# A change to a kernel

A Trainium2 kernel in raw Bass. Each change is traced through the code before it is run; then its result is given, and at the end why.

## The inputs

From the reference program:

~~~python
kernel_name = 'mk_decoder_postln_d1_seqx_r4_6a3bc6'
~~~

The reference program's inputs, by name, type and shape:

~~~text
x: float32 [64, 128, 256]
ctx_1024: float32 [64, 128, 256]
L0_attn_Wq: float32 [256, 256]
L0_attn_Wk: float32 [256, 256]
L0_attn_Wv: float32 [256, 256]
L0_attn_Wf: float32 [256, 256]
L0_attn_bf: float32 [256]
L0_attn_Wg: float32 [256, 256]
L0_attn_Wout: float32 [256, 256]
L0_attn_gamma: float32 [256]
L0_attn_beta: float32 [256]
L0_xattn_Wq: float32 [256, 256]
L0_xattn_bq: float32 [256]
L0_xattn_Wk: float32 [256, 256]
L0_xattn_bk: float32 [256]
L0_xattn_Wv: float32 [256, 256]
L0_xattn_bv: float32 [256]
L0_xattn_Wo: float32 [256, 256]
L0_xattn_bo: float32 [256]
L0_ffn_w_gate: float32 [768, 256]
L0_ffn_w_up: float32 [768, 256]
L0_ffn_w_down: float32 [256, 768]
~~~

## The kernel

This version passes the check below. Parts that the changes do not touch are left out, as marked.

~~~python
from contextlib import ExitStack
import concourse.bass as bass
from concourse import mybir
ALU = mybir.AluOpType
ACT = mybir.ActivationFunctionType
AX = mybir.AxisListType
F32 = mybir.dt.float32
F16 = mybir.dt.float16
BF16 = mybir.dt.bfloat16
I16 = mybir.dt.int16
U16 = mybir.dt.uint16
RMAX = bass.bass_isa.ReduceOp.max
P = 128
B, S, D = 64, 128, 256
# ... lines 15 to 18 left out
FF = 768
FC = FF // P
# ... lines 21 to 25 left out
QMAX = 32767.0
TINY = 1e-12
SIG_TOP = 65535.0 / 65536.0
class Chain:
    def __init__(self, eng, sem, start=0):
        self.eng, self.sem, self.start, self.n = eng, sem, start, 0
    def did(self, ins):
        ins.then_inc(self.sem, 1)
        self.n += 1
    def wait(self):
        self.eng.wait_ge(self.sem, self.start + self.n)
# ... lines 37 to 42 left out
def recurrence_block(nc, t, w, x_d, o_d):
# ... lines 44 to 46 left out
    NR = 4
# ... lines 48 to 56 left out
    with ExitStack() as ctx:
        def sb(name, shape, dt=F32):
            return ctx.enter_context(nc.sbuf_tensor(name, shape, dt))
        def sem(name):
            return ctx.enter_context(nc.semaphore(name))
        def bank(name):
            return ctx.enter_context(nc.psum_tensor(name, [P, 512], F32))
# ... lines 64 to 107 left out
        X = [bank(f"rec_x{i}") for i in range(4)]
        W = F + E
        WX, WU, WD = 4, 2 * FC * KC // 4, KC * FC // 4
        loaded = [sem(f"rec_loaded{i}") for i in range(2)]
        stored = [sem(f"rec_stored{i}") for i in range(2)]
# ... lines 113 to 132 left out
        with nc.Block() as block:
            @block.sync
            def _(sp):
# ... lines 136 to 140 left out
                def store(pair, slot):
                    sp.wait_ge(q["out_ready"], pair + 1)
                    sp.dma_start(o_d[bass.ds(2 * pair, 1)].rearrange("b t d -> (b t) d"), o[:, slot, 0:D]).then_inc(stored[slot], 16)
                    for chunk in range(NC):
                        sp.dma_start(o_d[bass.ds(2 * pair + 1, 1), rows(chunk)].rearrange("b t d -> (b t) d"),
                                     o[rows(place(1, chunk)), slot, D:]).then_inc(stored[slot], 16)
# ... lines 147 to 182 left out
            def _(pool):
                G = nc.gpsimd
# ... lines 185 to 240 left out
            def _(pe):
                T = nc.tensor
# ... lines 243 to 309 left out
                def across_half(n, part):
# ... lines 311 to 315 left out
                    for hd in range(part * HH, (part + 1) * HH):
                        for b in range(2):
                            at = slice(b * D + hd * HD, b * D + (hd + 1) * HD)
                            src, dst = halves[b], halves[1 - b]
# ... lines 320 to 322 left out
                def across_quarter(n, part):
# ... lines 324 to 326 left out
                    for hd in range(part * HH, (part + 1) * HH):
                        for b in range(2):
                            at = slice(b * D + hd * HD, b * D + (hd + 1) * HD)
                            for chunk in (0, 2):
                                src, dst = rows(place(b, chunk)), rows(place(b, chunk + 1))
# ... lines 332 to 334 left out
                def weights():
# ... lines 336 to 342 left out
                    up = [raw_ff[:, a, c_, kc * P:(kc + 1) * P] for kc in range(KC) for a in range(2) for c_ in range(FC)]
# ... lines 344 to 418 left out
            def _(act):
                A = nc.scalar
                A.preload_act_table_set("natural_log_exp_and_others")
                def turned(p):
                    act.wait_ge(q["x_made"], p + 1)
                    A.activation(xT.rearrange("p k n -> p (k n)"), F[0][:], ACT.Copy).then_inc(q["xT_ready"], 1)
                def step(p, s, before, front, back):
# ... lines 426 to 438 left out
                    for m in range(2):
                        A.activation(qm[:, s, :, m], F[1].rearrange("p (k n) -> p k n", k=KC), ACT.Copy,
                                     scale=parity[:, m:m + 1]).then_inc(q["q_ready"], 1)
# ... lines 442 to 444 left out
                    for k in range(NE):
                        act.wait_ge(q["e_made"], NE * p + k + 1)
                        for asks, r in USES[k]:
                            out = um[:, s, r] if asks else e[:, s, r]
                            A.activation(out, E[(s + k) % 2][:], ACT.Exp, bias=hidden[:, asks, r:r + 1] if r < NR else 0.0,
                                         scale=-1.0 if asks else 1.0).then_inc(q["e_ready"], 1)
                        if k == 1 and not (isinstance(p, int) and p == NP - 1):
                            turned(p + 1)
                def weights():
# ... lines 454 to 456 left out
                    for i in range(WU + WD):
                        high = t["w_uh"][:, i * 512:(i + 1) * 512] if i < WU else t["w_dh"][:, (i - WU) * 512:(i - WU + 1) * 512]
# ... lines 459 to 465 left out
            def _(dve):
# ... lines 467 to 532 left out
                            dve.sem_inc(qw["part"], 1)
                    chunks = su.rearrange("p (c n) -> p c n", c=2 * FC)
                    h.did(V.tensor_reduce(t["top_u"][:], chunks, AX.X, ALU.max))
# ... lines 536 to 547 left out
                def weights():
                    for i in range(WU + WD):
                        g = i if i < WU else i - WU
                        high, low = [t[n][:, g * 512:(g + 1) * 512] for n in (("w_uh", "w_ul") if i < WU else ("w_dh", "w_dl"))]
                        dve.wait_ge(qw["high"], i + 1)
                        V.tensor_tensor(low, W[(WX + i) % len(W)][:], high, ALU.subtract).then_inc(qw["split"], 1)
# ... lines 554 to 565 left out
                def split(p):
                    dve.wait_ge(q["h_ready"], p + 1)
                    wait_if(dve, q["e_made"], NE * p)
                    V.tensor_tensor(nlo[:], nl[:], nh[:], ALU.subtract).then_inc(q["n_ready"], 1)
                def weighted(n, s, part):
# ... lines 571 to 575 left out
                    src = e[:, s, 0:NR] if part == 0 else e[:, s, NR:]
# ... lines 577 to 640 left out
def attention_block(nc, t, x_d, ctx_d, o_d):
    NP = B // 2
    NR = 4
    with ExitStack() as ctx:
        def sb(name, shape, dt=F32):
            return ctx.enter_context(nc.sbuf_tensor(name, shape, dt))
        def sem(name):
            return ctx.enter_context(nc.semaphore(name))
        def bank(name):
            return ctx.enter_context(nc.psum_tensor(name, [P, 512], F32))
# ... lines 651 to 683 left out
        X = [bank(f"att_s{i}") for i in range(NR)]
# ... lines 685 to 710 left out
        with nc.Block() as block:
# ... lines 712 to 724 left out
            def _(pe):
                T = nc.tensor
# ... lines 727 to 867 left out
            def _(act):
                A = nc.scalar
# ... lines 870 to 878 left out
                def inverse(n):
# ... lines 880 to 885 left out
                    A.activation(rc[:], ld[:], ACT.Exp, scale=-1.0).then_inc(q["rc_ready"], 1)
                def context(p):
                    act.wait_ge(q["cT_made"], p + 1)
                    A.activation(flat(cT), F[1][:], ACT.Copy).then_inc(q["cT_ready"], 1)
                def step(p, s, before, front, attn, tail):
                    n0 = 2 * p - 2
                    if front:
                        act.wait_ge(q["xT_made"], p + 1)
                        A.activation(flat(xT), F[0][:], ACT.Copy).then_inc(q["xT_ready"], 1)
# ... lines 895 to 898 left out
                        for kc in range(KC):
                            A.activation(ogb[:, kc], F[2][:, kc * 2 * P:(kc + 1) * 2 * P], ACT.Identity,
                                         bias=t["beta"][:, kc:kc + 1], scale=t["gamma"][:, kc:kc + 1]).then_inc(q["ogb_ready"], 1)
                    if tail:
                        inverse(n0 - 1)
                    if attn:
                        act.wait_ge(q["x1T_made"], p)
                        A.activation(flat(x1T), F[0][:], ACT.Copy).then_inc(q["x1T_ready"], 1)
# ... lines 907 to 911 left out
                    if attn:
                        for kc in range(KC):
                            act.wait_ge(q["q_made"], 2 * p - 1 + kc)
                            for m in range(2):
                                A.activation(qm[:, kc, m], F[kc][:, 0:2 * P], ACT.Identity,
                                             bias=t["bq_half"][:, m, kc:kc + 1], scale=t["half"][:, m:m + 1]).then_inc(q["q_ready"], 1)
                    if front:
# ... lines 919 to 921 left out
                        A.activation(th[:], F[2][:], ACT.Tanh, scale=0.5).then_inc(q["th_ready"], 1)
# ... lines 923 to 931 left out
                act.wait_ge(qw["ready"], 1)
                steps(act, step)
            @block.vector
            def _(dve):
                V = nc.vector
                def constants():
# ... lines 938 to 943 left out
                    c.did(V.tensor_reduce(t["half"][:], own.rearrange("p (j m) -> p m j", m=2), AX.X, ALU.add))
# ... lines 945 to 949 left out
                    c.did(V.tensor_scalar(t["half"][:], t["half"][:], 1.0 / HD ** 0.5, None, ALU.mult))
# ... lines 951 to 957 left out
                    dve.sem_inc(qw["ready"], 1)
                def maxima(n):
# ... lines 960 to 962 left out
                    for j in range(NR):
# ... lines 964 to 966 left out
                        V.tensor_reduce(mneg[:, 4 * j:4 * j + 4], X[j].rearrange("p (h k) -> p h k", h=4),
                                        AX.X, ALU.max, negate=True).then_inc(q["s_taken"], 1)
# ... lines 969 to 973 left out
                def att(n):
                    dve.wait_ge(q["rc_ready"], n + 1)
                    V.tensor_tensor(attT.rearrange("p k n -> p (k n)"), NUM, rc[:], ALU.mult).then_inc(q["att_ready"], 1)
                def residual(n, s, b, pair):
# ... lines 978 to 980 left out
                    V.tensor_tensor(res2[:, b], BA[:, 0:D], x1b[:, s, b], ALU.add).then_inc(q["res2_ready"], 1)
                def stats2(n, b):
# ... lines 983 to 988 left out
                    V.tensor_scalar(mv_2[:, b, 1:2], mv_2[:, b, 1:2], EPS, None, ALU.add).then_inc(q["var_2"], 1)
                def apply2(n, b):
                    dve.wait_ge(q["rstd_2"], n + 1)
                    x2 = t["x2"][:, bass.ds(n, 1), :].rearrange("p a d -> p (a d)")
                    V.tensor_scalar(x2, res2[:, b], mv_2[:, b, 0:1], rs_2[:, b:b + 1], ALU.subtract, ALU.mult).then_inc(q["x2_ready"], 1)
                    dve.wait_ge(q["x2_ready"], n + 1)
                    V.tensor_reduce(t["x2_top"][:, bass.ds(n, 1)], x2, AX.X, ALU.max, apply_absolute_value=True)
                def stats(src, st, mv, var, chain, p):
# ... lines 997 to 1003 left out
                    V.tensor_scalar(mv[:, :, 1], mv[:, :, 1], EPS, None, ALU.add).then_inc(var, 1)
                def apply(src, mv, rs, rstd, out, ready, p):
                    dve.wait_ge(rstd, p + 1)
                    for b in range(2):
                        V.tensor_scalar(out[:, b], src[:, b], mv[:, b, 0:1], rs[:, b:b + 1],
                                        ALU.subtract, ALU.mult).then_inc(ready, 1)
                def stats_o(p, s, before):
                    dve.wait_ge(a_loaded[s], 48 * (before + 1))
# ... lines 1012 to 1019 left out
                def step(p, s, before, front, attn, tail):
# ... lines 1021 to 1031 left out
                    if front:
                        dve.wait_ge(q["th_ready"], p + 1)
                        V.scalar_tensor_tensor(sg[:], th[:], 1.0, F[2][:], ALU.add, ALU.mult).then_inc(q["sg_ready"], 1)
# ... lines 1035 to 1037 left out
                        V.tensor_tensor(yT.rearrange("p k n -> p (k n)"), sg[:], ogb.rearrange("p k n -> p (k n)"),
                                        ALU.mult).then_inc(q["y_ready"], 1)
# ... lines 1040 to 1047 left out
                    if front:
                        dve.wait_ge(q["wout_made"], p + 1)
                        wait_if(dve, q["x1_ready"], 2 * p)
                        V.tensor_tensor(res1.rearrange("p b d -> p (b d)"), xs[:, s].rearrange("p b d -> p (b d)"),
                                        F[2][:], ALU.add).then_inc(q["res1_ready"], 1)
# ... lines 1053 to 1068 left out
            def _(pool):
                G = nc.gpsimd
                def power(var, v, mv, rs, rstd):
                    pool.wait_ge(var, v)
                    G.tensor_tensor(rs, mv, t["half_pow"][:, 0:rs.shape[1]], ALU.pow).then_inc(rstd, 1)
                def step(p, s, before, front, attn, tail):
# ... lines 1075 to 1079 left out
                    if front:
                        power(q["var_1"], p + 1, mv_1[:, :, 1], rs_1[:], q["rstd_1"])
                        pool.wait_ge(q["x1_ready"], 2 * p + 2)
                        if tail:
                            pool.wait_ge(q["res2_ready"], n0)
                        G.tensor_tensor(x1b[:, s], x1[:], t["bo"][:].unsqueeze(1).to_broadcast([P, 2, D]),
                                        ALU.add).then_inc(q["x1b_ready"], 1)
                    if attn:
# ... lines 1088 to 1094 stand in the diff
    HC = FC // 2
    NG = 2 * NT
    W = HC * TOK
    I_MULT = 65536.0
    with ExitStack() as ctx:
        def sb(name, shape, dt=F32):
            return ctx.enter_context(nc.sbuf_tensor(name, shape, dt))
        def sem(name):
            return ctx.enter_context(nc.semaphore(name))
        top = sb("ff_top", [P, 2 * FC, NT])
        topg = sb("ff_topg", [P, NG])
        topr = sb("ff_topr", [P, 2 * FC])
        top1 = sb("ff_top1", [P, 2])
        topa = sb("ff_topa", [P, 2])
        sc = sb("ff_scales", [P, 16])
        cf = sb("ff_coef", [P, 2 * FC])
        peak = sb("ff_peak", [1, 1])
        ones_row = sb("ff_ones_row", [1, P])
        S_X, R_X, S_U, S_G, R_U, R_G, S_2, R_2, K_2, S_UO, R_O, K_O, K_Y, K_US = range(14)
        def one(i):
            return sc[:, i:i + 1]
# ... lines 1116 to 1119 left out
        whole = sb("ff_whole", [P, 2, 2, W], I16)
        with ExitStack() as c2:
            fixed_u = c2.enter_context(nc.sbuf_tensor("s2_other", [P, 2, W], U16))
        fixed_i = sb("s3_other", [P, 2, W], I16)
        src = sb("ff_in", [P, 2, W])
        ob = sb("ff_out", [P, 2, 2, W])
        with ExitStack() as c3:
            xq = c3.enter_context(nc.sbuf_tensor("ff_xq", [P, NT, 2, KC, TOK], F16))
        src2 = sb("ff_in2", [P, 2, W])
        srcs = (src, src2)
        whole4 = sb("s4_whole", [P, 2, 2, W], I16)
        hi = sb("s4_high", [P, 2, 2, W], F16)
        lo = sb("s4_low", [P, 2, 2, W], F16)
        y = sb("s4_y", [P, 2, BT * D])
        on = sb("s4_out", [P, 2, BT, D])
        st = sb("s4_st", [P, 2, BT, 6])
        mv = sb("s4_mv", [P, 2, BT, 2])
        rs = sb("s4_rs", [P, 2, BT])
# ... lines 1138 to 1149 stand in the diff
            return t[name][:, ((kc * 2 + a) * FC + c) * P:((kc * 2 + a) * FC + c + 1) * P]
        def chunk_products(T, bank_, a, c, tile, done):
            terms = [(wp, xp, kc) for kc in range(KC) for wp, xp in (("w_uh", 0), ("w_uh", 1), ("w_ul", 0))]
            for i, (wp, xp, kc) in enumerate(terms):
                m = T.matmul(bank_[:], weights(wp, kc, a, c), tile[:, xp, kc],
                             start=(i == 0), stop=(i == len(terms) - 1))
            m.then_inc(done, 1)
        def xq_tile(n):
            return xq[:, bass.ds(n, 1)].rearrange("p a h k n -> p (a h) k n")
        with nc.Block() as block:
            @block.sync
            def _(sp):
                for u in range(2):
# ... lines 1163 to 1168 stand in the diff
                def load(n, u, s):
                    sp.dma_start(srcs[u][:, s], part(g_d, n, s)).then_inc(loaded[u][s], 16)
# ... lines 1171 to 1180 stand in the diff
                        sp.wait_ge(stored[u][s], 16 * (NT // 2))
# ... lines 1182 to 1188 stand in the diff
                    for u in range(2):
                        for s in range(2):
                            sp.wait_ge(q["fixed"], 2 + 2 * (NT + 2 + 2 * j + u) + s + 1)
                            load(2 * j + u + 4, u, s)
                            store(u_d, NT + 2 + 2 * j + u, 2 * j + u + 2, u, s)
                for u in range(2):
                    for s in range(2):
                        sp.wait_ge(stored[u][s], 16 * (NT - 1))
                def fetch(p, n, u):
                    for s in range(2):
                        sp.wait_ge(q4["whole"], 2 * (p - 2) + s + 1)
                        sp.dma_start(ob[:, u, s], part(u_d, n, s)).then_inc(loaded4[u][s], 16)
                def give(p, n, u):
                    sp.wait_ge(q4["outs"], BT + BT * (p + 1))
                    sp.dma_start(out_d[bass.ds(n * BT, BT)].rearrange("b t d -> t b d"), on[:, u]).then_inc(stored4[u], 16)
# ... lines 1204 to 1208 left out
                with sp.Fori(0, NT // 2 - 3) as j:
# ... lines 1210 to 1212 left out
                for p in range(NT - 4, NT):
                    give(p, p - 2, p % 2)
                for u in range(2):
                    sp.wait_ge(stored4[u], 16 + 8 * NT)
            @block.scalar
# ... lines 1218 to 1223 stand in the diff
                def high(n, s):
                    act.wait_ge(q1["whole"], n + 1)
                    act.wait_ge(q1["turned"], 2 * n + 1)
                    A.activation(xh[:, s], xi[:, s], ACT.Copy).then_inc(q1["high"], 1)
                def keep(n):
                    for h in range(2):
# ... lines 1230 to 1280 stand in the diff
                    for s in range(2):
                        act.wait_ge(q4["whole"], 2 * p + s + 1)
                        act.wait_ge(q4["made"], 2 * p + 2)
                        A.activation(hi[:, u, s], whole4[:, u, s], ACT.Copy).then_inc(q4["high"], 1)
                def normed(p, u, before):
                    act.wait_ge(stored4[u], 16 * (before + 1))
                    act.wait_ge(q4["shift"], p + 1)
                    for b in range(BT):
                        A.activation(on[:, u, b], y[:, u, b * D:(b + 1) * D], ACT.Identity, bias=nb[:, u, b:b + 1],
                                     scale=rs[:, u, b:b + 1]).then_inc(q4["outs"], 1)
                high4(0, 0)
                high4(1, 1)
                with act.Fori(0, NT // 2 - 1) as j:
# ... lines 1294 to 1299 left out
            def _(pe):
                T = nc.tensor
                pe.sem_inc(q1["turned"], 4)
                pe.sem_inc(q4["made"], 4)
                def turn(n, s):
                    pe.wait_ge(q1["low"], n + 1)
                    for h, x in ((0, xh), (1, xl)):
                        pe.wait_ge(q1["kept"], 2 * n + h + 1)
                        for kc in range(KC):
                            for b in range(BT):
                                m = T.transpose(turnb[h][:, (kc * BT + b) * P:(kc * BT + b + 1) * P],
                                                x[:, s, b * D + kc * P:b * D + (kc + 1) * P], t["ident_h"][:])
                        m.then_inc(q1["turned"], 1)
# ... lines 1313 to 1321 stand in the diff
                T.matmul(banks[1][:, 0:1], ones_row[:], peak[:], start=True, stop=True).then_inc(q1["row"], 1)
                turn(0, 0)
                with pe.Fori(0, NT // 2 - 1) as j:
                    for u in range(2):
                        turn(2 * j + u + 1, (u + 1) % 2)
                        products(2 * j + u)
# ... lines 1328 to 1348 stand in the diff
                    for s in range(2):
                        for xp, ready, wps in ((hi, "high", ("w_dh", "w_dl")), (lo, "low", ("w_dh",))):
                            pe.wait_ge(q4[ready], 2 * p + s + 1)
                            pe.sem_inc(q["seen"], 1)
                            for b in range(BT):
                                out = banks[2 * u + b // 2][:, b % 2 * D:(b % 2 + 1) * D]
                                for k in range(HC):
                                    at = slice(k * TOK + b * S, k * TOK + (b + 1) * S)
                                    col = slice((s * HC + k) * D, (s * HC + k + 1) * D)
                                    for i, wp in enumerate(wps):
                                        m = T.matmul(out, xp[:, u, s, at], t[wp][:, col],
                                                     start=(s == 0 and xp is hi and b % 2 == 0 and k == 0 and i == 0),
                                                     stop=(s == 1 and xp is lo and k == HC - 1), skip_group_check=True)
                                if s == 1 and xp is lo and b % 2 == 1:
                                    m.then_inc(q4["made"], 1)
                with pe.Fori(0, NT // 2) as j:
                    for u in range(2):
                        down(2 * j + u, u)
            @block.gpsimd
# ... lines 1368 to 1385 stand in the diff
                    G.tensor_tensor(rs[:, u], mv[:, u, :, 1], t["half_pow"][:, 0:BT], ALU.pow).then_inc(q4["rstd"], 1)
                with pool.Fori(0, NT // 2) as j:
                    for u in range(2):
                        power(2 * j + u, u)
            @block.vector
            def _(dve):
                V = nc.vector
                v = Chain(dve, q["chain"])
                dve.sem_inc(q["maxed"], 4)
                dve.sem_inc(q4["summed"], 4)
                def all_parts(k):
                    v.wait()
                    dve.sem_inc(q["part"], 1)
                    dve.wait_ge(q["all"], k)
                v.did(V.memset(ones_row[:], 1.0))
                v.did(V.tensor_reduce(top1[:, 0:1], t["x2_top"][:], AX.X, ALU.max))
                v.wait()
                dve.sem_inc(q1["peak"], 1)
                dve.wait_ge(q1["row"], 1)
                v.did(V.tensor_reduce(peak[:], banks[0][0:1, 0:P], AX.X, ALU.max))
                v.wait()
                dve.sem_inc(q1["peak"], 1)
                dve.wait_ge(q1["row"], 2)
                v.did(V.tensor_scalar(one(S_X), banks[1][:, 0:1], 1.0 / QMAX, TINY, ALU.mult, ALU.max))
# ... lines 1410 to 1416 stand in the diff
                def rest(n, s):
# ... lines 1418 to 1432 stand in the diff
                rest(1, 1)
                with dve.Fori(0, (NT - 2) // 2) as j:
                    for u in range(2):
# ... lines 1436 to 1459 stand in the diff
                    V.tensor_tensor(ob[:, u, s], whole[:, u, s], other[:, s], ALU.mult).then_inc(q["prod"], 1)
                def largest(m, k, u, s):
# ... lines 1462 to 1471 stand in the diff
                    for s in range(2):
                        dve.wait_ge(q["rounded"], m * FC + (s + 1) * HC)
                        dve.wait_ge(stored[u][s], 16 * (stores + 1))
# ... lines 1475 to 1486 stand in the diff
                v.wait()
                v.did(V.reciprocal(one(R_2), one(S_2)))
                v.wait()
                v.did(V.tensor_scalar(one(K_2), one(R_2), one(S_G), 1.0 / I_MULT, ALU.mult, ALU.mult))
                v.wait()
                dve.sem_inc(q["ready"], 1)
                v.did(V.tensor_scalar(one(K_US), one(S_U), one(S_2), None, ALU.mult))
                for u in range(2):
                    sweep3(NT + u, u, u, NT // 2 - 1)
                with dve.Fori(0, NT // 2 - 1) as j:
                    for u in range(2):
# ... lines 1498 to 1504 stand in the diff
                v.wait()
                v.did(V.reciprocal(one(R_O), one(S_UO)))
                v.wait()
                v.did(V.tensor_scalar(one(K_O), one(K_US), one(R_O), None, ALU.mult))
                v.did(V.tensor_scalar(one(K_Y), one(S_UO), t["top_d"][:], None, ALU.mult))
                v.wait()
                PER = 2 * BT
                def integers4(u, s):
                    V.tensor_scalar(whole4[:, u, s], ob[:, u, s], one(K_O), None, ALU.mult).then_inc(q4["whole"], 1)
                def rest4(p, u):
                    for s in range(2):
                        dve.wait_ge(q4["high"], 2 * p + s + 1)
                        V.tensor_tensor(lo[:, u, s], whole4[:, u, s], hi[:, u, s], ALU.subtract).then_inc(q4["low"], 1)
                def summed(p, n, u):
                    wait_if(dve, q4["outs"], BT * p)
                    for i in range(2):
                        dve.wait_ge(q4["made"], 4 + 2 * p + i + 1)
                        V.scalar_tensor_tensor(y[:, u, i * 2 * D:(i + 1) * 2 * D], banks[2 * u + i][:], one(K_Y),
                                               t["x2"][:, bass.ds(n * BT + 2 * i, 2), :].rearrange("p b d -> p (b d)"),
                                               ALU.mult, ALU.add).then_inc(q4["summed"], 1)
                def stats(p, u):
# ... lines 1526 to 1534 left out
                    V.tensor_scalar(mv[:, u, :, 1], mv[:, u, :, 1], EPS, None, ALU.add).then_inc(q4["var"], 1)
                def shift(p, u):
                    dve.wait_ge(q4["rstd"], p + 1)
                    V.scalar_tensor_tensor(nb[:, u], mv[:, u, :, 0], -1.0, rs[:, u], ALU.mult,
                                           ALU.mult).then_inc(q4["shift"], 1)
                def step4(p, n, u, before, ahead=True):
                    summed(p, n, u)
                    if ahead:
                        for s in range(2):
                            dve.wait_ge(loaded4[u][s], 16 * (before + 1))
# ... lines 1545 to 1556 left out
                with dve.Fori(0, NT // 2 - 2) as j:
                    for u in range(2):
                        step4(2 * j + u + 2, 2 * j + u, u, j + 1)
                step4(NT - 2, NT - 4, 0, 0, ahead=False)
                step4(NT - 1, NT - 3, 1, 0, ahead=False)
def decoder_layer(nc, x_d, ctx_d, w, out_d):
    with ExitStack() as ctx:
        def sb(name, shape, dt=F32):
            return ctx.enter_context(nc.sbuf_tensor(name, shape, dt))
# ... lines 1566 to 1571 stand in the diff
            "ident": sb("ident", [P, P]), "ident_b": sb("ident_b", [P, P], BF16), "ident_h": sb("ident_h", [P, P], F16),
            "half_pow": sb("half_pow", [P, 4]), "stats_seen": stats_seen,
            "w_uh": sb("w_uh", [P, KC * 2 * FC * P], F16), "w_ul": sb("w_ul", [P, KC * 2 * FC * P], F16),
            "w_dh": sb("w_dh", [P, FC * D], F16), "w_dl": sb("w_dl", [P, FC * D], F16),
            "top_u": sb("top_u", [P, 2 * FC]), "top_d": sb("top_d", [P, 1]),
            "x2": sb("x2", [P, B, D]), "x2_top": sb("x2_top", [P, B]),
        }
        with ExitStack() as early:
            def se(name, shape, dt=F32):
                return early.enter_context(nc.sbuf_tensor(name, shape, dt))
            t.update({
                "half": se("half", [P, 2]), "bq_half": se("bq_half", [P, 2, KC]), "ones_half": se("ones_half", [P, 2, 2 * HD]),
# ... lines 1584 to 1587 left out
                "w_x": se("w_x", [P, 4, KC, D]),
                "gamma": se("gamma", [P, KC]), "beta": se("beta", [P, KC]),
                "bq": se("bq", [P, KC]), "bk": se("bk", [P, KC]),
                "bv": se("bv", [P, D]), "bo": se("bo", [P, D]),
                "v_half": se("v_half", [P, 2, 2, HH, 6 * HD]),
                "raw_ff": se("raw_ff", [P, 2, FC, D]), "raw_down": se("raw_down", [P, KC, FF]),
# ... lines 1594 to 1600 stand in the diff
    "xq": "L0_xattn_Wq", "bq": "L0_xattn_bq", "xk": "L0_xattn_Wk", "bk": "L0_xattn_bk",
    "xv": "L0_xattn_Wv", "bv": "L0_xattn_bv", "xo": "L0_xattn_Wo", "bo": "L0_xattn_bo",
    "gate": "L0_ffn_w_gate", "up": "L0_ffn_w_up", "down": "L0_ffn_w_down",
}
def kernel(**inputs):
    import numpy as np
# ... lines 1607 to 1610 left out
    for short, name in {"x": "x", "ctx": "ctx_1024", **NAMES}.items():
        a = np.ascontiguousarray(inputs[name])
        arrays[f"in_{short}"] = a
        aps[short] = nc.dram_tensor(f"in_{short}", a.shape, mybir.dt.from_np(a.dtype), kind="ExternalInput").ap()
    out = nc.dram_tensor("out_0", (B, S, D), F32, kind="ExternalOutput").ap()
# ... lines 1616 to 1618 left out
~~~

## The check

Each version is built for the chip and then run in the instruction-level simulator with its race detector on. The run must end, and the outputs must be finite and agree with the reference within bounds. A version can fail by a data race, a semaphore race, a deadlock, NaN or inf, wrong values, a read of memory that it has not written, or a refusal by the build. The simulator fills memory that was never written with NaN and refuses most reads of bytes that still belong to an earlier tile.

## Change 1, to the kernel above

~~~diff
--- before.py
+++ after.py
@@ -1088,7 +1088,7 @@
                         power(q["var_2"], n0 + 1, mv_2[:, 0, 1:2], rs_2[:, 0:1], q["rstd_2"])
                 power(q["var_o"], 1, mv_o[:, :, 1], rs_o[:], q["rstd_o"])
                 steps(pool, step)
-def feedforward_block(nc, t, g_d, u_d, out_d):
+def feedforward_block(nc, t, r_d, g_d, u_d, out_d):
     TOK = 512
     NT = B * S // TOK
     BT = TOK // S
@@ -1138,12 +1138,14 @@
         nb = sb("s4_nb", [P, 2, BT])
         banks = [ctx.enter_context(nc.psum_tensor(f"ff_bank{i}", [P, 512], F32)) for i in range(6)]
         turnb = [ctx.enter_context(nc.psum_tensor(f"ff_turn{i}", [P, 1024], F16)) for i in range(2)]
-        q1 = {n: sem("s1_" + n) for n in "peak row whole high low turned kept made maxed".split()}
+        q1 = {n: sem("s1_" + n) for n in "peak row whole high low turned kept made maxed held peaks".split()}
         q = {n: sem("ff_" + n) for n in "chain part all ready made rounded sourced fixed prod maxed seen".split()}
         q4 = {n: sem("s4_" + n) for n in "whole high low made summed var rstd shift outs chain".split()}
         stored, loaded, loaded4 = ([[sem(f"ff_{n}{u}{s}") for s in range(2)] for u in range(2)]
                                    for n in ("stored", "loaded", "fetched"))
         stored4 = [sem(f"s4_stored{u}") for u in range(2)]
+        raw_out = [[sem(f"raw_out{u}{s}") for s in range(2)] for u in range(2)]
+        raw_in = [sem(f"raw_in{s}") for s in range(2)]
         def part(d, n, s):
             return d[bass.ds(n, 1), :, s * W:(s + 1) * W].rearrange("a p n -> (a p) n")
         def weights(name, kc, a, c):
@@ -1163,6 +1165,16 @@
                     sp.sem_inc(stored4[u], 16)
                     for s in range(2):
                         sp.sem_inc(stored[u][s], 16)
+                        sp.sem_inc(raw_out[u][s], 16)
+                def keep_raw(n, u, s):
+                    sp.wait_ge(q1["held"], FC + n * FC + (s + 1) * HC)
+                    sp.dma_start(part(r_d, n, s), ob[:, u, s]).then_inc(raw_out[u][s], 16)
+                def fetch_raw(n, s):
+                    sp.dma_start(src[:, s], part(r_d, n, s)).then_inc(raw_in[s], 16)
+                def refill(m, n):
+                    for s in range(2):
+                        sp.wait_ge(q["rounded"], m * FC + (s + 1) * HC)
+                        fetch_raw(n, s)
                 def store(d, m, n, u, s):
                     sp.wait_ge(q["prod"], 4 + 2 * m + s + 1)
                     sp.dma_start(part(d, n, s), ob[:, u, s]).then_inc(stored[u][s], 16)
@@ -1171,10 +1183,29 @@
                 with sp.Fori(0, NT // 2 - 1) as j:
                     for u in range(2):
                         for s in range(2):
+                            keep_raw(2 * j + u, u, s)
+                for s in range(2):
+                    sp.wait_ge(raw_out[0][s], 16 * 3)
+                    fetch_raw(2, s)
+                for u in range(2):
+                    for s in range(2):
+                        keep_raw(NT - 2 + u, u, s)
+                for u in range(2):
+                    for s in range(2):
+                        sp.wait_ge(raw_out[u][s], 16 * (1 + NT // 2))
+                with sp.Fori(0, NT // 2 - 2) as j:
+                    for u in range(2):
+                        refill(2 * j + u, 2 * j + u + 3)
+                        for s in range(2):
                             store(g_d, 2 * j + u, 2 * j + u + 2, u, s)
+                for u in range(2):
+                    refill(NT - 4 + u, (NT - 1 + u) % NT)
+                    for s in range(2):
+                        store(g_d, NT - 4 + u, NT - 2 + u, u, s)
+                refill(NT - 2, 1)
                 for s in range(2):
                     sp.wait_ge(stored[0][s], 16 * 2)
-                    sp.wait_ge(q["fixed"], 2 + 2 * (NT - 1) + s + 1)
+                    sp.wait_ge(q["rounded"], (NT - 1) * FC + (s + 1) * HC)
                     load(2, 0, s)
                 for u in range(2):
                     for s in range(2):
@@ -1182,7 +1213,7 @@
                 for u in range(2):
                     for s in range(2):
                         store(u_d, NT + u, u, u, s)
-                sp.wait_ge(q["made"], (NT + 3) * FC)
+                sp.wait_ge(q["made"], 3 * FC)
                 for s in range(2):
                     load(3, 1, s)
                 with sp.Fori(0, NT // 2 - 2) as j:
@@ -1218,6 +1249,7 @@
             def _(act):
                 A = nc.scalar
                 act.sem_inc(q1["kept"], 2)
+                act.sem_inc(q1["held"], FC)
                 act.sem_inc(q["prod"], 4)
                 act.sem_inc(q["fixed"], 2)
                 act.sem_inc(q4["outs"], BT)
@@ -1230,51 +1262,70 @@
                         act.wait_ge(q1["turned"], 4 + 2 * n + h + 1)
                         A.activation(xq[:, bass.ds(n, 1), h].rearrange("p a k n -> p (a k n)"),
                                      turnb[h][:], ACT.Copy).then_inc(q1["kept"], 1)
+                def hold(n, u, s, before):
+                    act.wait_ge(raw_out[u][s], 16 * (before + 1))
+                    act.wait_ge(q1["peaks"], 2 * n + s + 1)
+                    for k in range(HC):
+                        c = s * HC + k
+                        act.wait_ge(q1["made"], n * FC + c + 1)
+                        A.activation(ob[:, u, s, k * TOK:(k + 1) * TOK], banks[c][:], ACT.Copy).then_inc(q1["held"], 1)
                 high(0, 0)
                 high(1, 1)
+                keep(0)
                 with act.Fori(0, (NT - 2) // 2) as j:
                     for u in range(2):
-                        keep(2 * j + u)
+                        keep(2 * j + u + 1)
+                        hold(2 * j + u, u, 0, j)
                         high(2 * j + u + 2, u)
-                keep(NT - 2)
+                        hold(2 * j + u, u, 1, j)
                 keep(NT - 1)
+                for u in range(2):
+                    for s in range(2):
+                        hold(NT - 2 + u, u, s, NT // 2 - 1)
                 A.preload_act_table_set("sigmoid_and_others")
-                def rounds(m, u, s, a):
+                def rounds(m, u, s, a, from_):
                     act.wait_ge(q["prod"], 2 * m + s + 1)
                     for k in range(HC):
                         c = s * HC + k
-                        act.wait_ge(q["made"], m * FC + c + 1)
-                        A.activation(whole[:, u, s, k * TOK:(k + 1) * TOK], banks[c][:], ACT.Copy,
+                        if a == 0:
+                            act.wait_ge(q["made"], (m - NT) * FC + c + 1)
+                        A.activation(whole[:, u, s, k * TOK:(k + 1) * TOK], from_(c, k), ACT.Copy,
                                      scale=cf[:, a * FC + c:a * FC + c + 1]).then_inc(q["rounded"], 1)
-                def sigmoid(m, u, s):
+                def sigmoid(m, u, s, before):
                     act.wait_ge(q["rounded"], m * FC + (s + 1) * HC)
-                    act.wait_ge(q["fixed"], 2 * m + s + 1)
-                    A.activation(src[:, s], whole[:, u, s], ACT.Sigmoid, scale=one(S_G)).then_inc(q["sourced"], 1)
-                def gate(m, u):
-                    for s in range(2):
-                        rounds(m, u, s, 1)
-                        sigmoid(m, u, s)
+                    act.wait_ge(raw_out[u][s], 16 * (1 + NT // 2))
+                    act.wait_ge(stored[u][s], 16 * (before + 1))
+                    act.wait_ge(q["maxed"], 2 * m + s + 1)
+                    A.activation(ob[:, u, s], whole[:, u, s], ACT.Sigmoid, scale=one(S_G)).then_inc(q["sourced"], 1)
+                def gate(m, u, before):
+                    for s in range(2):
+                        act.wait_ge(raw_in[s], 16 * (m + 1))
+                        rounds(m, u, s, 1, lambda c, k: src[:, s, k * TOK:(k + 1) * TOK])
+                        sigmoid(m, u, s, before)
+                def up(m, u, s):
+                    rounds(m, u, s, 0, lambda c, k: banks[c][:])
                 act.wait_ge(q["ready"], 1)
                 with act.Fori(0, NT // 2) as j:
                     for u in range(2):
-                        gate(2 * j + u, u)
+                        gate(2 * j + u, u, j)
+                act.wait_ge(q["ready"], 2)
                 def level(m, s, x):
                     act.wait_ge(q["prod"], 2 + 2 * m + s + 1)
                     act.sem_inc(q["seen"], 1)
                     A.activation(fixed_i[:, s], x, ACT.Copy, scale=one(K_2)).then_inc(q["fixed"], 1)
                 for u in range(2):
                     for s in range(2):
-                        rounds(NT + u, u, s, 0)
+                        up(NT + u, u, s)
                         if u == 1:
                             level(NT + u, s, ob[:, u, s])
                     if u == 0:
-                        act.wait_ge(q["ready"], 2)
+                        act.wait_ge(q["ready"], 3)
                         for s in range(2):
                             level(NT + u, s, ob[:, u, s])
                 with act.Fori(0, NT // 2 - 1) as j:
                     for u in range(2):
                         for s in range(2):
-                            rounds(NT + 2 + 2 * j + u, u, s, 0)
+                            up(NT + 2 + 2 * j + u, u, s)
                             act.wait_ge(loaded[u][s], 16 * (j + 1))
                             level(NT + 2 + 2 * j + u, s, srcs[u][:, s])
                 def high4(p, u):
@@ -1313,9 +1364,9 @@
                 def products(n):
                     pe.wait_ge(q1["kept"], 2 + 2 * n + 2)
                     tile = xq_tile(n)
-                    for k in range(2 * FC):
-                        pe.wait_ge(q1["maxed"], n * 2 * FC + k + 1)
-                        chunk_products(T, banks[k % 6], k // FC, k % FC, tile, q1["made"])
+                    for c in range(FC):
+                        pe.wait_ge(q1["held"], n * FC + c + 1)
+                        chunk_products(T, banks[c], 1, c, tile, q1["made"])
                 pe.wait_ge(q1["peak"], 1)
                 T.transpose(banks[0][0:1, 0:P], top1[:, 0:1], t["ident"][:]).then_inc(q1["row"], 1)
                 pe.wait_ge(q1["peak"], 2)
@@ -1328,21 +1379,24 @@
                 turn(NT - 1, 1)
                 products(NT - 2)
                 products(NT - 1)
-                def sweep(m, n, a):
+                def up_first(n, taken, done):
                     tile = xq_tile(n)
                     for c in range(FC):
-                        pe.wait_ge(q["rounded"], (m - 1) * FC + c + 1)
-                        chunk_products(T, banks[c], a, c, tile, q["made"])
-                first = xq_tile(2)
-                for c in range(FC):
-                    pe.wait_ge(q1["maxed"], NT * 2 * FC + c + 1)
-                    chunk_products(T, banks[c], 1, c, first, q["made"])
+                        pe.wait_ge(taken, done * FC + c + 1)
+                        chunk_products(T, banks[c], 0, c, tile, q1["made"])
+                def up_again(n, taken, done):
+                    tile = xq_tile(n)
+                    for c in range(FC):
+                        pe.wait_ge(taken, done * FC + c + 1)
+                        chunk_products(T, banks[c], 0, c, tile, q["made"])
+                up_first(2, q1["held"], NT)
                 with pe.Fori(0, NT - 3) as j:
-                    sweep(j + 1, j + 3, 1)
+                    up_first(j + 3, q1["maxed"], j)
                 for n in range(2):
-                    sweep(NT - 2 + n, n, 1)
-                with pe.Fori(0, NT) as j:
-                    sweep(NT + j, j, 0)
+                    up_first(n, q1["maxed"], NT - 3 + n)
+                up_again(0, q1["maxed"], NT - 1)
+                with pe.Fori(0, NT - 1) as j:
+                    up_again(j + 1, q["rounded"], NT + j)
                 def down(p, u):
                     for i in range(BT // 2):
                         pe.wait_ge(q4["summed"], 2 * p + i + 1)
@@ -1368,18 +1422,20 @@
             def _(pool):
                 G = nc.gpsimd
                 pool.wait_ge(q["part"], 1)
-                nc.gpsimd.partition_all_reduce(topa[:], top1[:], P, RMAX).then_inc(q["all"], 1)
-                def share(m, s):
+                nc.gpsimd.partition_all_reduce(topa[:, 0:1], top1[:, 0:1], P, RMAX).then_inc(q["all"], 1)
+                def share(m, u, s):
                     pool.wait_ge(q["sourced"], 2 * m + s + 1)
                     pool.wait_ge(q["prod"], 2 + 2 * m + s + 1)
                     pool.sem_inc(q["seen"], 1)
-                    G.tensor_scalar(fixed_u[:, s], src[:, s], I_MULT, 0.0, ALU.mult, ALU.add).then_inc(q["fixed"], 1)
-                with pool.Fori(0, NT) as j:
-                    for s in range(2):
-                        share(j, s)
-                pool.wait_ge(q["part"], 2)
-                nc.gpsimd.partition_all_reduce(topa[:, 0:1], top1[:, 0:1], P, RMAX).then_inc(q["all"], 1)
-                pool.wait_ge(q["part"], 3)
+                    G.tensor_scalar(fixed_u[:, s], ob[:, u, s], I_MULT, 0.0, ALU.mult, ALU.add).then_inc(q["fixed"], 1)
+                with pool.Fori(0, NT // 2) as j:
+                    for u in range(2):
+                        for s in range(2):
+                            share(2 * j + u, u, s)
+                for k in (2, 3):
+                    pool.wait_ge(q["part"], k)
+                    nc.gpsimd.partition_all_reduce(topa[:, 0:1], top1[:, 0:1], P, RMAX).then_inc(q["all"], 1)
+                pool.wait_ge(q["part"], 4)
                 nc.gpsimd.partition_all_reduce(topa[:, 0:1], top1[:, 0:1], P, RMAX).then_inc(q["all"], 1)
                 def power(p, u):
                     pool.wait_ge(q4["var"], p + 1)
@@ -1410,7 +1466,7 @@
                 v.wait()
                 v.did(V.reciprocal(one(R_X), one(S_X)))
                 v.wait()
-                dve.sem_inc(q1["maxed"], 6)
+                dve.sem_inc(q1["peaks"], 4)
                 def integers(n, s):
                     V.tensor_scalar(xi[:, s], t["x2"][:, bass.ds(n * BT, BT), :].rearrange("p b d -> p (b d)"),
                                     one(R_X), None, ALU.mult).then_inc(q1["whole"], 1)
@@ -1418,15 +1474,21 @@
                     dve.wait_ge(q1["high"], n + 1)
                     dve.wait_ge(q1["turned"], 2 * n + 2)
                     V.tensor_tensor(xl[:, s], xi[:, s], xh[:, s], ALU.subtract).then_inc(q1["low"], 1)
+                def highest(m, n, c):
+                    dve.wait_ge(q1["made"], (NT + m) * FC + c + 1)
+                    V.tensor_reduce(top[:, c, bass.ds(n, 1)], banks[c][:], AX.X, ALU.max,
+                                    apply_absolute_value=True).then_inc(q1["maxed"], 1)
                 def maxima(n, u, ahead):
-                    for k in range(2 * FC):
-                        dve.wait_ge(q1["made"], n * 2 * FC + k + 1)
-                        V.tensor_reduce(top[:, k, bass.ds(n, 1)], banks[k % 6][:], AX.X, ALU.max,
-                                        apply_absolute_value=True).then_inc(q1["maxed"], 1)
-                        if ahead and k == 1:
-                            integers(n + 2, u)
-                        if ahead and k == 5:
-                            rest(n + 2, u)
+                    if ahead:
+                        dve.wait_ge(q1["low"], n + 1)
+                        integers(n + 2, u)
+                    for s in range(2):
+                        dve.wait_ge(q1["held"], FC + n * FC + (s + 1) * HC)
+                        V.tensor_reduce(top[:, FC + s * HC:FC + (s + 1) * HC, bass.ds(n, 1)].rearrange("p c a -> p (c a)"),
+                                        ob[:, u, s].rearrange("p (c n) -> p c n", c=HC), AX.X, ALU.max,
+                                        apply_absolute_value=True).then_inc(q1["peaks"], 1)
+                    if ahead:
+                        rest(n + 2, u)
                 integers(0, 0)
                 integers(1, 1)
                 rest(0, 0)
@@ -1436,24 +1498,37 @@
                         maxima(2 * j + u, u, True)
                 maxima(NT - 2, 0, False)
                 maxima(NT - 1, 1, False)
-                dve.wait_ge(q1["maxed"], 6 + NT * 2 * FC)
-                v.did(V.tensor_reduce(topr[:], top[:], AX.X, ALU.max))
-                v.wait()
-                v.did(V.tensor_tensor(topr[:], topr[:], t["top_u"][:], ALU.mult))
-                v.wait()
-                v.did(V.tensor_reduce(top1[:], topr.rearrange("p (a c) -> p a c", a=2), AX.X, ALU.max))
-                all_parts(1)
-                v.did(V.tensor_scalar(topa[:], topa[:], one(S_X), 1.0 / QMAX, ALU.mult, ALU.mult))
-                v.wait()
-                v.did(V.tensor_scalar(sc[:, S_U:S_G + 1], topa[:], TINY, None, ALU.max))
-                v.wait()
-                v.did(V.reciprocal(sc[:, R_U:R_G + 1], sc[:, S_U:S_G + 1]))
-                v.wait()
-                for a in range(2):
-                    v.did(V.tensor_scalar(cf[:, a * FC:(a + 1) * FC], t["top_u"][:, a * FC:(a + 1) * FC],
-                                          one(S_X), one(R_U + a), ALU.mult, ALU.mult))
-                v.wait()
-                dve.sem_inc(q["ready"], 1)
+                def peak_of(a):
+                    half = slice(a * FC, (a + 1) * FC)
+                    if a:
+                        dve.wait_ge(q1["peaks"], 4 + NG)
+                    else:
+                        dve.wait_ge(q1["maxed"], NT * FC)
+                    v.did(V.tensor_reduce(topr[:, half], top[:, half], AX.X, ALU.max))
+                    v.wait()
+                    v.did(V.tensor_tensor(topr[:, half], topr[:, half], t["top_u"][:, half], ALU.mult))
+                    v.wait()
+                    v.did(V.tensor_reduce(top1[:, 0:1], topr[:, half], AX.X, ALU.max))
+                    v.wait()
+                    dve.sem_inc(q["part"], 1)
+                def scale_of(a, k):
+                    half = slice(a * FC, (a + 1) * FC)
+                    dve.wait_ge(q["all"], k)
+                    v.did(V.tensor_scalar(topa[:, 1:2], topa[:, 0:1], one(S_X), 1.0 / QMAX, ALU.mult, ALU.mult))
+                    v.wait()
+                    v.did(V.tensor_scalar(one(S_U + a), topa[:, 1:2], TINY, None, ALU.max))
+                    v.wait()
+                    v.did(V.reciprocal(one(R_U + a), one(S_U + a)))
+                    v.wait()
+                    v.did(V.tensor_scalar(cf[:, half], t["top_u"][:, half], one(S_X), one(R_U + a), ALU.mult, ALU.mult))
+                    v.wait()
+                    dve.sem_inc(q["ready"], 1)
+                peak_of(1)
+                for c in range(FC):
+                    highest(0, 2, c)
+                scale_of(1, 1)
+                for c in range(FC):
+                    highest(1, 3, c)
                 def product(m, u, s, other):
                     dve.wait_ge(q["fixed"], 2 + 2 * m + s + 1)
                     dve.wait_ge(q["maxed"], 2 * m + s + 1)
@@ -1462,10 +1537,18 @@
                     dve.wait_ge(q["prod"], 4 + 2 * m + s + 1)
                     V.tensor_reduce(topg[:, bass.ds(2 * k + s, 1)], ob[:, u, s],
                                     AX.X, ALU.max, apply_absolute_value=True).then_inc(q["maxed"], 1)
-                def sweep2(m, u, stores):
-                    for s in range(2):
-                        dve.wait_ge(stored[u][s], 16 * (stores + 1))
+                def sweep2(m, u, n):
+                    for s in range(2):
                         product(m, u, s, fixed_u)
+                        for c in (2 * s, 2 * s + 1):
+                            highest(m + 2, n, c)
+                    for s in range(2):
+                        largest(m, m, u, s)
+                        highest(m + 2, n, 4 + s)
+                def sweep2_last(m, u, then):
+                    for s in range(2):
+                        product(m, u, s, fixed_u)
+                    then()
                     for s in range(2):
                         largest(m, m, u, s)
                 def sweep3(m, k, u, stores):
@@ -1475,12 +1558,16 @@
                         product(m, u, s, fixed_i)
                     for s in range(2):
                         largest(m, k, u, s)
-                with dve.Fori(0, NT // 2) as j:
-                    for u in range(2):
-                        sweep2(2 * j + u, u, j)
+                with dve.Fori(0, NT // 2 - 2) as j:
+                    for u in range(2):
+                        sweep2(2 * j + u, u, 2 * j + u + 4)
+                for u in range(2):
+                    sweep2(NT - 4 + u, u, u)
+                sweep2_last(NT - 2, 0, lambda: peak_of(0))
+                sweep2_last(NT - 1, 1, lambda: scale_of(0, 2))
                 dve.wait_ge(q["maxed"], 4 + NG)
                 v.did(V.tensor_reduce(top1[:, 0:1], topg[:], AX.X, ALU.max))
-                all_parts(2)
+                all_parts(3)
                 v.did(V.tensor_scalar(topa[:, 1:2], topa[:, 0:1], one(S_G), 1.0 / (I_MULT * QMAX), ALU.mult, ALU.mult))
                 v.wait()
                 v.did(V.tensor_scalar(one(S_2), topa[:, 1:2], TINY, None, ALU.max))
@@ -1498,7 +1585,7 @@
                         sweep3(NT + 2 + 2 * j + u, 2 + 2 * j + u, u, NT // 2 + j)
                 dve.wait_ge(q["maxed"], 4 + 2 * NG)
                 v.did(V.tensor_reduce(top1[:, 0:1], topg[:], AX.X, ALU.max))
-                all_parts(3)
+                all_parts(4)
                 v.did(V.tensor_scalar(topa[:, 1:2], topa[:, 0:1], one(K_US), 1.0 / QMAX, ALU.mult, ALU.mult))
                 v.wait()
                 v.did(V.tensor_scalar(one(S_UO), topa[:, 1:2], TINY, None, ALU.max))
@@ -1566,6 +1653,7 @@
         NT = B * S // 512
         stats_seen = ctx.enter_context(nc.semaphore("stats_seen"))
         o_d = nc.dram_tensor("rec_scratch", (B, S, D), F32).ap()
+        r_d = nc.dram_tensor("raw_scratch", (NT, P, FC * 512), F32).ap()
         g_d = nc.dram_tensor("gate_scratch", (NT, P, FC * 512), F32).ap()
         u_d = nc.dram_tensor("product_scratch", (NT, P, FC * 512), F32).ap()
         t = {
@@ -1594,7 +1682,7 @@
             })
             recurrence_block(nc, t, w, x_d, o_d)
             attention_block(nc, t, x_d, ctx_d, o_d)
-        feedforward_block(nc, t, g_d, u_d, out_d)
+        feedforward_block(nc, t, r_d, g_d, u_d, out_d)
 NAMES = {
     "q": "L0_attn_Wq", "k": "L0_attn_Wk", "v": "L0_attn_Wv", "f": "L0_attn_Wf", "bf": "L0_attn_bf",
     "g": "L0_attn_Wg", "out": "L0_attn_Wout", "gamma": "L0_attn_gamma", "beta": "L0_attn_beta",
~~~

### Trace

1. Hunks in order.
 - Signature, semaphores: `r_d`; `held`, `peaks`, `raw_out[u][s]`, `raw_in[s]`.
 - Sync: `keep_raw` stores `ob` to `r_d`; `fetch_raw`/`refill` read it into `src`; the `load(2)` and `load(3)` waits are altered.
 - Scalar: `hold` copies banks 0-5 to `ob`; `gate` rounds from `src` and writes its sigmoid into `ob`; `up` rounds from banks.
 - Tensor: `products` makes gate chunks only; `up_first`, `up_again`.
 - Pool: `share` reads `ob`; four all-reduces.
 - Vector: `maxima` reads `ob`; `highest` reads banks; `peak_of`, `scale_of`, `sweep2`, `sweep2_last`.
 - Caller: DRAM scratch `r_d`.
 Constants: NT=16, FC=6, HC=3, BT=4, NG=32, W=1536.

2. Banks in the first pass. `products(n)` waits `held >= 6n+c+1`. Act adds 6 first, so tile 0 needs 1..6, met at once; tile 1 needs 7..12, given by hold(0); tile 15 needs 91..96, given by hold(14). `hold` waits `made >= 6n+c+1`. Could PE overwrite banks 0 and 1 while Vector still reads the peak row, now that the Vector increment of `maxed` is gone? `products(0)` waits `kept >= 4`, hence keep(0), turn(0), `low >= 1`, and rest(0) follows the peak reads and `v.wait()` on Vector. That ordering covers both banks.

3. `ob` in the first pass. hold(n,s) waits `peaks >= 2n+s+1`; with 4 preloaded, maxima(n-2,s) gives 4+2(n-2)+s+1, the same number. It also waits `raw_out >= 16(before+1)`: n=0 needs 16 (the preload), n=2 needs 32, n=14 needs 128, which is seven stores after the preload. `keep_raw` waits 6+6n+3(s+1), which matches hold's count. Since each hold waits for the slot's previous store, one store per semaphore is in flight, so the Trainium skill's warning on two DMAs sharing a semaphore is respected.

4. Does the first pass stall? Act: high 0, high 1, keep 0, keep 1, hold(0,0), high 2, hold(0,1), keep 2. PE: turn 0, turn 1, products 0, turn 2. turn(1) needs `kept` 3 and 4, given by keep(0). high(2) needs `whole` 3 from `integers(2)`, which now waits only `low >= 1`. Vector then waits `held` 9 and 12; rest(2) needs high(2), issued between the two holds. turn(2) needs `low` 3. keep(2) follows turn(2). The last trip: loops give keep 1..14, hold 0..13, high 2..15; rest(15) lies in maxima(13), which hold(13) feeds before keep(15). No cycle. `integers(n+2)` overwrites `xi` after rest(n), which itself followed high(n).

5. Does anything of the raw tile come back too early? fetch_raw(2) waits `raw_out[0][s] >= 48`: preload plus tiles 0 and 2. Tile 4's store cannot be issued before 48, because hold(4) waits it. Other fetches follow the wait for 144 on all four semaphores, 16+8*16. gate(m) waits `raw_in >= 16(m+1)`: first fetch tile 2 for m=0; refill(0) tile 3 for m=1; refill(12) tile 15, refill(13) tile 0, refill(14) tile 1 for m=15. Each refill waits `rounded >= 6m+3(s+1)`, Act's last read of that half of `src`.

6. `src` and `ob` are now written while `xi`, `xh`, `xl` are live. Those declarations are left out, so any overlap cannot be settled from the printed lines; `whole` is still written only after `ready`, which follows every product.

7. Up banks. up_first(2) waits `held` 97..102; hold(15) ends at 102. up_first(3) waits `maxed` 1..6 from highest(0). Trip j=12, tile 15, waits 73..78 from highest(12). Tiles 0 and 1 wait highest(13) and highest(14); up_again(0) waits 91..96 from highest(15). up_again(1) waits `rounded` 97..102, from up(16). `highest(m)` waits `made` 6(16+m)+c+1, matching. In sweep2 the columns run 0,1,2,3,4,5, so `maxed` rises in column order. Tiles: highest(m+2) carries n=m+4, and m=12,13 carry 0,1: all 16 columns of `top` are written.

8. Sweep of gates. sigmoid(m) writes `ob` after `maxed >= 2m+s+1`, that is largest(m-2), and `stored >= 16(j+1)`, the previous store. share(m) waits sourced; product(m) waits `fixed >= 2+2m+s+1` before overwriting `ob`, so the removed `stored` wait in sweep2 is covered by sigmoid's. rounds(m) waits product(m-2) before rewriting `whole`. `fixed_u` is protected by share's wait on product(m-1). sp's store(m) follows refill(m), and gate(m+1) needs only refill(m): no cycle.

9. Could the all-reduces deadlock? Pool serves `part` 1, then all shares, then 2, 3, and 4 later. scale_of(0,2) waits `all >= 2` after Vector issued product(15). share(15,1) needs `prod` 34 from product(14) and sigmoid(15), which needs largest(13) and tile 1. All precede. `top1[:, 0:1]` is rewritten by peak_of(0) after `all >= 1`, and after scale_of(0,2) by the reduce before all_parts(3). `ready` goes 1, 2, 3; Act waits 2 before using `cf` columns 0-5 and 3 before K_2. Same-engine dependent reads in both helpers have `v.wait()`, as the Trainium skill requires on Vector.

10. Tail. `load(2,0)` waits `rounded` 90+3(s+1), the last read of `src`, and store(0)'s 32. `src2` takes 12288 bytes at the place where `xq` was freed; an `xq` tile is 4096, so it covers tiles 0-2. `made >= 18` now counts up_again 0,1,2 from zero. up_first's reads precede on PE, whose matmuls complete in order. Closed. level(16) writes `fixed_i` after `prod` 35+s, product(15).

11. Legality: Pool touches `ob`, SBUF only; PSUM reads are by Act and Vector. `top[...].rearrange("p c a -> p (c a)")` joins a step of 16 with a unit dimension; three elements at step 16 are expressible. The Trainium skill does not say how the builder merges it.

12. Weighing: every count traced agrees, first, middle and last. The riskiest new access is Act's `hold` and sigmoid writing `ob` beside the DMA stores; `act.wait_ge(raw_out[u][s], 16 * (before + 1))` and the `stored` wait close it. The remaining doubts are the hidden allocation and the unit-dimension merge. The forecast is a pass.

Verdict before the run: it passes the check (chance of passing: 82 in 100).

### Result

The version passed the check.

## Why change 1 passed

A near version failed with a data race:

~~~text
PsumBankConflict: PSUM bank conflict (core 0): DVE READ(ff_bank0) and the earlier Activation READ(ff_bank0) both use PSUM bank 0, partitions 0-31, and nothing orders them: the earlier instruction is Activation instruction #1460 and engine DVE is only synchronized with Activation instructions through #1457.
Prior Instruction I-7160 : ACT Activation wait:S[s1_made]>=R[Activation_tmp_7157] out=[dt.float32@ff_out_set:[[6144, 128], [1, 512]]] in=[dt.float32@ff_bank0_set:[[512, 128], [1, 512]], 0, 1, 0] func=ActivationFunctionType.Copy  update:S[s1_held]++1
[cut]
~~~

From that version to this one (the hunks that bear on the fault; 6 others are left out):

~~~diff
--- before.py
+++ after.py
@@ -1265,4 +1265,5 @@
                 def hold(n, u, s, before):
                     act.wait_ge(raw_out[u][s], 16 * (before + 1))
+                    act.wait_ge(q1["peaks"], 2 * n + s + 1)
                     for k in range(HC):
                         c = s * HC + k
@@ -1365,5 +1366,4 @@
                     tile = xq_tile(n)
                     for c in range(FC):
-                        pe.wait_ge(q1["maxed"], n * FC + c + 1)
                         pe.wait_ge(q1["held"], n * FC + c + 1)
                         chunk_products(T, banks[c], 1, c, tile, q1["made"])
@@ -1380,10 +1380,8 @@
                 products(NT - 2)
                 products(NT - 1)
-                def up_first(m, n, held):
+                def up_first(n, taken, done):
                     tile = xq_tile(n)
                     for c in range(FC):
-                        pe.wait_ge(q1["maxed"], (NT + m) * FC + c + 1)
-                        if held:
-                            pe.wait_ge(q1["held"], NT * FC + c + 1)
+                        pe.wait_ge(taken, done * FC + c + 1)
                         chunk_products(T, banks[c], 0, c, tile, q1["made"])
                 def up_again(n, taken, done):
@@ -1392,10 +1390,10 @@
                         pe.wait_ge(taken, done * FC + c + 1)
                         chunk_products(T, banks[c], 0, c, tile, q["made"])
-                up_first(0, 2, True)
+                up_first(2, q1["held"], NT)
                 with pe.Fori(0, NT - 3) as j:
-                    up_first(j + 1, j + 3, False)
+                    up_first(j + 3, q1["maxed"], j)
                 for n in range(2):
-                    up_first(NT - 2 + n, n, False)
-                up_again(0, q1["maxed"], 2 * NT)
+                    up_first(n, q1["maxed"], NT - 3 + n)
+                up_again(0, q1["maxed"], NT - 1)
                 with pe.Fori(0, NT - 1) as j:
                     up_again(j + 1, q["rounded"], NT + j)
@@ -1477,15 +1475,19 @@
                     dve.wait_ge(q1["turned"], 2 * n + 2)
                     V.tensor_tensor(xl[:, s], xi[:, s], xh[:, s], ALU.subtract).then_inc(q1["low"], 1)
-                def highest(m, a, n, c):
-                    dve.wait_ge(q1["made"], m * FC + c + 1)
-                    V.tensor_reduce(top[:, a * FC + c, bass.ds(n, 1)], banks[c][:], AX.X, ALU.max,
+                def highest(m, n, c):
+                    dve.wait_ge(q1["made"], (NT + m) * FC + c + 1)
+                    V.tensor_reduce(top[:, c, bass.ds(n, 1)], banks[c][:], AX.X, ALU.max,
                                     apply_absolute_value=True).then_inc(q1["maxed"], 1)
                 def maxima(n, u, ahead):
-                    for c in range(FC):
-                        highest(n, 1, n, c)
-                        if ahead and c == 1:
-                            integers(n + 2, u)
-                        if ahead and c == FC - 1:
-                            rest(n + 2, u)
+                    if ahead:
+                        dve.wait_ge(q1["low"], n + 1)
+                        integers(n + 2, u)
+                    for s in range(2):
+                        dve.wait_ge(q1["held"], FC + n * FC + (s + 1) * HC)
+                        V.tensor_reduce(top[:, FC + s * HC:FC + (s + 1) * HC, bass.ds(n, 1)].rearrange("p c a -> p (c a)"),
+                                        ob[:, u, s].rearrange("p (c n) -> p c n", c=HC), AX.X, ALU.max,
+                                        apply_absolute_value=True).then_inc(q1["peaks"], 1)
+                    if ahead:
+                        rest(n + 2, u)
                 integers(0, 0)
                 integers(1, 1)
~~~

The place most likely to break is the gate banks: Scalar's `hold` and Vector's maximum both want each chunk as soon as `s1_made` rises. In the near version the only wait either had on the chunk itself was `made`: `hold` copied `banks[c][:]`, and `maxima` called `highest(n, 1, n, c)`, which reduced the same bank. Two engines could read bank 0 together. The message names the Activation Copy out of `ff_bank0` and a DVE read with no order between them; the DVE instruction is not printed, but is likely that `highest`.

The passing version gives each bank one reader per chunk. `maxima` waits `dve.wait_ge(q1["held"], FC + n * FC + (s + 1) * HC)` and reduces `ob[:, u, s]`, so only Scalar reads gate banks. Of the up chunks, those of `up_first` are read by `highest` and those of `up_again` by Scalar's `up`. The first of them waits `held` 97 to 102 in `up_first(2, q1["held"], NT)`, and its `made` starts at 97, so in each bank Vector's read follows Scalar's last `hold` copy. `products` can then wait on `held` alone. `hold`'s new wait on `peaks` keeps Scalar from overwriting `ob` before Vector's maximum two tiles earlier.

The deciding rule is in the message and on the PSUM skill page: two engines on one bank and quadrant collide, reads against reads included.

On a chip. No chip run of this version is shown, and a pass in the simulator leaves that open.

The trace in hindsight. Step 7 comes nearest: `held` 97 to 102 before the first up chunk. With step 1's "`maxima` reads `ob`" it leaves each bank one reader per chunk. No step asks whether Scalar and Vector could read one bank together, and step 12 ranks `ob` as riskiest.

Step 6, "`ready`, which follows every product": the first `ready` follows all 16 gate `products`, but up chunks run later. Step 8, "gate(m+1) needs only refill(m)": it also waits for product(m-1), largest(m-1) and an earlier store; there is still no cycle.

Step 6 left the overlap with `xi`, `xh`, `xl` to left-out lines and step 11 the merged unit dimension to the builder; the pass settles both for the check.

To carry over. When a change gives a PSUM bank a second reading engine, check that the two reads are ordered with each other, since a shared wait on the matmul leaves them free to collide.
